# A change to a kernel

A Trainium2 kernel in raw Bass. Each change is traced through the code before it is run; then its result is given, and at the end why.

## The inputs

From the reference program:

~~~python
kernel_name = 'mk_gnn_preln_d4_gnn_r8_81ebe8'
~~~

The reference program's inputs, by name, type and shape:

~~~text
x: float32 [12500, 64]
src: int32 [212500]
dst: int32 [212500]
edge_attr_64: float32 [212500, 64]
edge_weight: float32 [212500]
L0_gnn_weight: float32 [16, 64]
L0_gnn_gamma: float32 [64]
L0_gnn_beta: float32 [64]
L1_gnn_weight: float32 [64, 64]
L1_gnn_bias: float32 [64]
L2_gnn_W1: float32 [64, 64]
L2_gnn_b1: float32 [64]
L2_gnn_W2: float32 [64, 64]
L2_gnn_b2: float32 [64]
L3_gnn_u: float32 [16, 64]
L3_gnn_W1a: float32 [128, 64]
L3_gnn_g1a: float32 [64]
L3_gnn_b1a: float32 [64]
L3_gnn_W1b: float32 [64, 64]
L3_gnn_g1b: float32 [64]
L3_gnn_b1b: float32 [64]
L3_gnn_W2a: float32 [192, 64]
L3_gnn_g2a: float32 [64]
L3_gnn_b2a: float32 [64]
L3_gnn_W2b: float32 [64, 64]
L3_gnn_g2b: float32 [64]
L3_gnn_b2b: float32 [64]
~~~

## The kernel

This version passes the check below. Parts that the changes do not touch are left out, as marked.

~~~python
from contextlib import ExitStack
import concourse.bass as bass
from concourse import mybir
F32 = mybir.dt.float32
BF16 = mybir.dt.bfloat16
I32 = mybir.dt.int32
I16 = mybir.dt.int16
ALU = mybir.AluOpType
ACT = mybir.ActivationFunctionType
AX = mybir.AxisListType.X
ENG = mybir.EngineType
P = 128
N = 12500
E = 212500
# ... lines 15 to 24 left out
TP = -(-NT // UNIT) * UNIT
ROUNDS = TP // UNIT
PAD = NP
# ... lines 28 to 45 left out
PARTS = 3 * D
# ... lines 47 to 60 left out
CB = 8
# ... lines 62 to 70 left out
BANK = 512
SPARE = NB + 2
BUCKETS = NB + 1
RW = D + 1
# ... lines 75 to 77 left out
SB = 16
Q = NB // 2
GP = 7
# ... lines 81 to 98 left out
def sems(nc, *names):
    return {n: new_semaphore(nc, n) for n in names}
# ... lines 101 to 104 left out
def allocate(nc, ctx):
# ... lines 106 to 112 left out
    m.both = arena[:, 0:BOTH]
# ... lines 114 to 143 left out
    m.reached = arena[:, at:at + 12 * P // 2].bitcast(BF16).rearrange("p (c e f) -> p c e f", c=2, e=6)
# ... lines 145 to 168 left out
    m.turned = (m.ext[:, 2 * GP * P:3 * GP * P], m.ext[:, 3 * GP * P:4 * GP * P])
# ... lines 170 to 184 left out
    m.found = tables[:, at + AIMED:at + 2 * AIMED]
# ... lines 186 to 189 left out
    m.group_ends = m.granule_no
# ... lines 191 to 224 left out
    m.row = {n: sb(f"row_{n}", [P, D]) for n in ROWS}
# ... lines 226 to 230 left out
    m.upto16, m.from16, m.ident16, m.iota16 = (sb(f"{n}16", [P, P], BF16) for n in ("upto", "from", "ident", "iota"))
# ... lines 232 to 235 left out
    m.iota_row = sb("iota_row", [P, P])
# ... lines 237 to 247 left out
    m.banks = ctx.enter_context(nc.psum_tensor("banks", [P, 8 * 512], F32))
# ... lines 249 to 300 left out
def plan_edges(nc, m, a):
    with ExitStack() as ctx:
        s = sems(nc, "src_in", "dst_in", "ew_in", "flat_in", "ends_in", "x_in", "numbers", "rows16", "rows_out",
                 "keys", "tiles", "plan_out", "plan_in", "narrow", "bias", "less", "less_act", "halved", "hist",
                 "summed", "tiles_of", "upto_known", "blank", "lane", "ended", "rows", "filled", "loaded", "u_done")
# ... lines 306 to 473 left out
        def _(pe):
# ... lines 475 to 477 left out
            nc.tensor.matmul(m.psum[1][0:NB, 0:1], hist[:, 0:NB], m.ones[:, 0:1], start=True, stop=True).then_inc(s["summed"], 1)
            pe.wait_ge(s["tiles_of"], 4)
            nc.tensor.matmul(m.psum[2][:, 0:BUCKETS], wide_tiles[0:NB, :], m.upto[0:NB, 0:BUCKETS], start=True, stop=True
                             ).then_inc(s["summed"], 1)
def layer_norm(nc, m, degrees=None, table=None, copy=None):
    with ExitStack() as ctx:
        s = sems(nc, "mean", "centred", "square", "variance", "rooted", "degree", "normed", "kept")
        centred = m.work[:, 0:NB * D].rearrange("p (b f) -> p b f", b=NB)
        h = m.h[:, :, 0:D]
        to = h if table is None else centred
# ... lines 488 to 548 left out
def after(u, n=0):
# ... lines 550 to 552 left out
def in_pairs(engine, units, body, lead=None):
# ... lines 554 to 570 left out
def node_product(nc, m, sources, weight, put, rows=None, low_beyond=False):
    with ExitStack() as ctx:
        s = sems(nc, "brought", "turned", "columns", "product", "put", "partial", "low", "kept")
        block = ctx.enter_context(nc.Block())
        @block.gpsimd
        def _(pool):
            def body(i, n):
                g = 2 * i + n
                pool.wait_ge(s["turned"], two_before(g))
                settle(pool)
                bring(nc, pool, sources, g, m.together[n]).then_inc(s["brought"], 1)
            pool.sem_inc(s["turned"], 4)
            in_pairs(pool, GROUPS, body)
        @block.tensor
        def _(pe):
            def turn(i, n):
# ... lines 587 to 589 left out
                for b, (lo, hi) in enumerate(BANKS):
# ... lines 591 to 593 left out
                    last.then_inc(s["turned"], 1)
            def multiply(i, n):
                g = 2 * i + n
                pe.wait_ge(s["put"], two_before(g))
                for b, (lo, hi) in enumerate(BANKS):
                    pe.wait_ge(s["columns"], after(g, b + 1))
                    for q in range(lo, hi):
                        to = m.psum[4 + n * 2 + b][:, (q - lo) * P:(q - lo + 1) * P]
                        last = nc.tensor.matmul(to, m.turned[n][:, q * P:(q + 1) * P], weight[:, :], start=True, stop=True)
                    last.then_inc(s["product"], 1)
            pe.sem_inc(s["columns"], 4)
            pe.sem_inc(s["put"], 4)
            in_pairs(pe, GROUPS, multiply, lead=turn)
        @block.scalar
        def _(act):
            def body(i, n):
                g = 2 * i + n
                act.wait_ge(s["product"], two_before(g))
                for b, (lo, hi) in enumerate(BANKS):
                    act.wait_ge(s["turned"], after(g, b + 1))
                    nc.scalar.activation(m.turned[n][:, lo * P:hi * P], m.psum[n * 2 + b][:, 0:(hi - lo) * P],
                                         ACT.Copy).then_inc(s["columns"], 1)
# ... lines 616 to 618 left out
        def _(dve):
            def body(i, n):
                g = 2 * i + n
                for b, (lo, hi) in enumerate(BANKS):
                    dve.wait_ge(s["product"], after(g, b + 1))
                    put(dve, s["partial"], g, b, m.psum[4 + n * 2 + b][:, 0:(hi - lo) * P]
                        .rearrange("p (b f) -> p b f", f=D)).then_inc(s["put"], 1)
# ... lines 626 to 629 left out
            if low_beyond:
                dve.wait_ge(s["low"], 1)
                dve.wait_ge(s["put"], after(GROUPS - 1, 2))
                last = rows[:, (NB - 1) * D:NB * D]
                nc.vector.tensor_scalar(last, last, low, None, ALU.add).then_inc(s["low"], 1)
        if rows is not None:
            @block.sync
            def _(sp):
                table = m.table.rearrange("(b p) f -> p b f", p=P)
                size = 2 * GP
                def store(at, ready):
                    sp.wait_ge(s["put"], ready)
# ... lines 642 to 657 left out
def put_shifted_rows_with_edges(nc, m, to):
    def put(dve, partial, g, b, rows):
        lo, hi = BANKS[b]
        has_edge = m.din[:, bass.ds(g * (2 * GP) + 2 * lo, 2 * (hi - lo))].unsqueeze(2).to_broadcast([P, 2 * (hi - lo), D])
        part = group_of(to, g, lo, hi)
        nc.vector.tensor_tensor(part, rows, row_over(m, b), ALU.add).then_inc(partial, 1)
        dve.wait_ge(partial, g * 2 + b + 1)
        return nc.vector.tensor_tensor(part, part, has_edge, ALU.mult)
    return put
def settle(engine):
    engine.nop(nofuse=True)
# ... lines 669 to 674 left out
def group(nc, engine, plan, row, k, most):
    return run_values(nc, engine, plan[32 * row:32 * row + 1, bass.ds(k, 8)], most)
def scatter_by_source(nc, m, a):
    with ExitStack() as ctx:
        s = sems(nc, "blank", "onehot", "z", "z_added", "cleared", "opened", "seeded", "marked", "ranked", "placed", "moved", "idx",
                 "scaled", "row", "hid", "counted", "below", "held")
# ... lines 681 to 684 left out
        s |= sems(nc, "filled", "rows_stored", "rows_back")
# ... lines 686 to 737 left out
        def _(dve):
            v = nc.vector
            v.memset(m.z_ring, 0.0).then_inc(s["blank"], 1)
            v.memset(out[:, :, D:RW], 1.0).then_inc(s["blank"], 1)
            v.memset(m.support[:, NB * D:SPARE * D], 0.0).then_inc(s["blank"], 1)
            dve.wait_ge(s["opened"], 1)
            v.tensor_copy(rank, m.counters[:, :]).then_inc(s["blank"], 1)
            dve.wait_ge(s["blank"], 4)
# ... lines 746 to 750 left out
            def beats(i, first, ranks):
                blocks, slots = {}, {}
                def mark(j):
                    n = i * RING + j
                    v.tensor_scalar(m.marks[:, j % 4, 0:BUCKETS], m.iota16[:, 0:BUCKETS], m.bucket[:, bass.ds(n, 1)], None, ALU.is_equal
                                    ).then_inc(s["marked"], 1)
                def place(j):
# ... lines 758 to 761 left out
                    v.scalar_tensor_tensor(m.junk[:, j % 2, 0:BUCKETS], m.iota_row[:, 0:BUCKETS], m.bucket[:, bass.ds(n, 1)],
                                           rank, ALU.is_equal, ALU.mult,
                                           accum_out=m.place[:, j % (2 * CH):j % (2 * CH) + 1]).then_inc(s["placed"], 1)
                def aim(c):
# ... lines 766 to 773 left out
                    dve.wait_ge(s["row"], i * quads + c * (CH // QUAD) + PAIRS_EARLY)
                    dve.wait_ge(s["moved"], turn + 3)
                    v.scalar_tensor_tensor(m.idx[:, to:to + CH], lane, float(TSS), tile, ALU.mult, ALU.add).then_inc(s["idx"], 1)
                def match(j):
                    k = i * RING + LAG + j
                    if (LAG + j) % 8 == 0:
                        for to, row, most in ((blocks, 0, SPARE - 1), (slots, 2, RING - 1)):
                            to.update(enumerate(group(nc, ENG.DVE, m.plan, row, k, most), j))
# ... lines 782 to 794 left out
                for j in range(first, RING + 2):
# ... lines 796 to 801 left out
                    if j >= first + 2:
# ... lines 803 to 812 left out
        def _(pe):
# ... lines 814 to 817 left out
            pe.wait_ge(s["blank"], 4)
# ... lines 819 to 830 left out
            def beats(i, first, with_pairs):
                blocks = {}
                for j in range(first, RING):
# ... lines 834 to 842 left out
                    if with_pairs and j % QUAD == 2:
# ... lines 844 to 846 left out
                        pe.wait_ge(s["row"], i * quads + n - 1 + PAIRS_EARLY)
# ... lines 848 to 861 left out
        def _(act):
            a_ = nc.scalar
            act.sem_inc(s["row"], PAIRS_EARLY)
# ... lines 865 to 869 left out
            def quad(i, first=False, last=False):
                for n in range(quads):
# ... lines 872 to 879 left out
                    for e in range(QUAD):
                        if not first or j >= 2 * CH:
                            act.wait_ge(scattered[slot + e], i * (16 * RING // (2 * CH)) + j // (2 * CH) * 16)
                        settle(act)
                        done = a_.activation(out[:, slot + e, 0:D], z[:, e * D:(e + 1) * D], ACT.Copy,
                                             scale=m.ew[:, bass.ds(t + e, 1)])
                    done.then_inc(s["scaled"], 1)
                    a_.activation(out[:, slot:slot + QUAD, REC_LANE:REC_DST + 1], m.pack[:, bass.ds(t, QUAD), :], ACT.Copy)
                    act.wait_ge(s["hid"], q + 1)
                    a_.activation(out[:, slot:slot + QUAD, REC_HID:REC_HID + D],
                                  m.psum[bank_of(n)][:, 0:QUAD * D].rearrange("p (s f) -> p s f", f=D), ACT.Copy).then_inc(s["row"], 1)
                    act.wait_ge(s["scaled"], q + 1)
                    a_.activation(z, m.zero[:, 0:1].to_broadcast([P, QUAD * D]), ACT.Copy).then_inc(s["cleared"], 1)
# ... lines 893 to 898 left out
            quad(0, first=True)
            with act.Fori(1, ROUNDS - 1) as i:
                quad(i)
            quad(ROUNDS - 1, last=True)
        @block.gpsimd
        def _(pool):
            pool.wait_ge(s["filled"], 16 * NB)
            with pool.Fori(0, ROUNDS) as i:
                for j in range(RING):
# ... lines 908 to 911 left out
                    if j % QUAD == 0:
                        pool.wait_ge(s["row"], i * quads + j // QUAD + 1 + PAIRS_EARLY)
# ... lines 914 to 919 left out
def sum_by_source(nc, m, sums):
    with ExitStack() as ctx:
        s = sems(nc, "blank", "lanes", "targets", "rest", "lo", "onehot", "room", "summed", "copied", "evacuated", "halfway", "whole")
        rec_in = ring(nc, "rec_in", DEEP)
        block = ctx.enter_context(nc.Block())
        chunks = BODY // SB
# ... lines 926 to 937 left out
        def _(sp):
            with sp.Fori(0, BODIES) as i:
                for c in range(chunks):
                    n = i * chunks + c
                    sp.wait_ge(s["summed"], n * SB + SB)
# ... lines 943 to 949 left out
        def _(dve):
            v = nc.vector
            v.memset(m.banks[:, :], 0.0).then_inc(s["blank"], 1)
            v.memset(m.lanes_sorted[:, TS:TSX], -1.0)
            v.memset(m.dst_sorted[:, TS:TSX], float(NOWHERE))
            v.tensor_copy(m.numbers16[:, :, :], m.iota_row[:, :].unsqueeze(2).to_broadcast([P, P, CB])).then_inc(s["blank"], 1)
            v.sem_inc(s["rest"], 1)
            dve.wait_ge(s["blank"], 2)
            v.sem_inc(s["evacuated"], BANK_COUNT)
            with dve.Fori(0, BODIES) as i:
                for c in range(chunks):
                    n = i * chunks + c
                    dve.wait_ge(rec_in[c % DEEP], arrived(i, c))
                    dve.wait_ge(s["summed"], n * SB + SB)
# ... lines 964 to 976 left out
        def _(pe):
            pe.sem_inc(s["summed"], early)
            with pe.Fori(0, BODIES) as i:
                for c in range(chunks):
                    n = i * chunks + c
                    for half in range(SB // CB):
                        first = n * SB + half * CB
                        banks = run_values(nc, ENG.PE, m.sorted_bank[0:1, bass.ds(first, CB)], (BANK_COUNT - 1) * BANK)
                        pe.wait_ge(s["room"], first + CB)
# ... lines 986 to 989 left out
                        for j in range(CB):
                            parts = upper[:, :, c % DEEP * SB + half * CB + j, 0:RW, 1]
                            to = m.banks[:, bass.ds(banks[j], width)].rearrange("p (n f) -> p n f", n=3)
                            nc.tensor.matmul(to, m.onehot16[:, c % DEEP, half, :, j], parts,
                                             start=False, stop=False, skip_group_check=True).then_inc(s["summed"], 1)
        @block.scalar
        def _(act):
            a = nc.scalar
            act.sem_inc(s["whole"], BANK_COUNT)
            for b in range(NB):
                if b % 8 == 0:
                    ends = bounded_values(nc, ENG.Activation, m.tiles_upto[0:1, b:min(b + 8, NB)], TS)
                act.wait_ge(s["summed"], ends[b % 8] + early)
                act.wait_ge(s["whole"], b + 1)
                settle(act)
                a.activation(m.part_sums[:, b % BANK_COUNT, :], m.banks[:, bank_of(b)], ACT.Copy).then_inc(s["copied"], 1)
                act.wait_ge(s["copied"], b + 1)
                a.activation(m.banks[:, bank_of(b)], m.zero[:, 0:1].to_broadcast([P, width]), ACT.Copy).then_inc(s["evacuated"], 1)
# ... lines 1008 to 1019 left out
def plan_targets(nc, m):
    with ExitStack() as ctx:
        s = sems(nc, "made", "turned", "numbers", "stored", "back", "clear", "known", "picked", "chosen")
# ... lines 1023 to 1027 left out
        wide, before, junk = m.both[0:NB, 10 * SPARE:10 * SPARE + P], whole(12), whole(13)
        group_no, block_of, row_of = (m.both[:, 14 * SPARE + n * KD:14 * SPARE + (n + 1) * KD] for n in range(3))
        rows_i = m.both[:, 15 * SPARE:15 * SPARE + 3 * KD].bitcast(I32).rearrange("p (r c) -> p r c", r=3)
        first, steps = whole(17), whole(18)
# ... lines 1032 to 1039 left out
        def _(dve):
# ... lines 1041 to 1060 left out
            dve.wait_ge(s["turned"], 2)
# ... lines 1062 to 1068 left out
            dve.wait_ge(s["turned"], 5)
# ... lines 1070 to 1087 left out
            dve.wait_ge(s["turned"], 6)
            link(v.tensor_copy(first, m.psum[6][:, 0:BUCKETS]))
            link(v.scalar_tensor_tensor(first, before, -float(GRAN * P), first, ALU.mult, ALU.add))
            link(v.tensor_copy(steps[:, 0:1], first[:, 0:1]))
            link(v.tensor_tensor(steps[:, 1:NB], first[:, 1:NB], first[:, 0:NB - 1], ALU.subtract))
# ... lines 1093 to 1108 left out
            for n in range(2):
                cols = slice(n * half, (n + 1) * half)
                link(v.tensor_tensor(m.group_ends[0:BUCKETS, cols], m.psum[n][0:BUCKETS, 0:half], base[0:BUCKETS, cols], ALU.subtract))
# ... lines 1112 to 1116 left out
        def _(pe):
            pe.wait_ge(s["made"], 7)
            nc.tensor.transpose(m.psum[0][0:NB, 0:NB], held[:, 0:NB], m.ident[0:NB, 0:NB]).then_inc(s["turned"], 1)
            nc.tensor.transpose(m.psum[1][0:NB, 0:NB], upto[:, 0:NB], m.ident[0:NB, 0:NB]).then_inc(s["turned"], 1)
            nc.tensor.matmul(m.psum[2][0:NB, 0:NB], held[:, 0:NB], m.upto[0:NB, 0:NB], start=True, stop=True).then_inc(s["turned"], 1)
            pe.wait_ge(s["made"], 14)
            nc.tensor.matmul(m.psum[3][:, 0:BUCKETS], wide, m.upto[0:NB, 0:BUCKETS], start=True, stop=True).then_inc(s["turned"], 1)
            nc.tensor.matmul(m.psum[5][0:NB, 0:1], m.upto[0:NB, 0:NB], need_f, start=True, stop=True).then_inc(s["turned"], 1)
            nc.tensor.matmul(m.psum[6][:, 0:BUCKETS], m.ones[0:NB, :], upto[:, 0:BUCKETS], start=True, stop=True).then_inc(s["turned"], 1)
# ... lines 1126 to 1146 left out
def split_parts(nc, m, with_lanes):
    with ExitStack() as ctx:
        s = sems(nc, "high", "rest", "middle", "low", "lanes", "lanes_out", "stored", "blank")
# ... lines 1150 to 1157 left out
        def _(dve):
            v = nc.vector
            v.memset(m.parts[:, NB:SPARE, :], 0.0).then_inc(s["blank"], 1)
# ... lines 1161 to 1167 left out
        def _(act):
            a = nc.scalar
            for n, rows in enumerate(halves):
                a.activation(part(0, rows), work[:, rows, :], ACT.Copy).then_inc(s["high"], 1)
            for n, rows in enumerate(halves):
                act.wait_ge(s["rest"], n + 1)
                a.activation(part(1, rows), rest[:, rows, :], ACT.Copy).then_inc(s["middle"], 1)
            if with_lanes:
                for n in range(0, TSX, QUAD):
                    act.wait_ge(s["lanes"], n // QUAD + 1)
                    size = min(QUAD, TSX - n)
                    a.activation(lane_rows[:, n:n + size], m.psum[n // QUAD][:, 0:size], ACT.Copy).then_inc(s["lanes_out"], 1)
        if with_lanes:
            @block.tensor
            def _(pe):
                for n in range(0, TSX, P):
                    done = nc.tensor.matmul(m.psum[n // QUAD][:, n % QUAD:n % QUAD + P], m.lanes_sorted[:, n:n + P], m.ident16[:, :],
                                            start=True, stop=True)
                    if (n + P) % QUAD == 0 or n + P == TSX:
                        done.then_inc(s["lanes"], 1)
            @block.sync
            def _(sp):
                sp.wait_ge(s["lanes_out"], -(-TSX // QUAD))
                sp.dma_start(m.lanes_dram.rearrange("(k t p) -> t k p", t=P, p=P), lane_rows.rearrange("t (k p) -> t k p", p=P)
                             ).then_inc(s["stored"], 16)
# ... lines 1193 to 1199 stand in the diff
        block = ctx.enter_context(nc.Block())
        chunks = BODY // SB
        assert chunks % 5 == 0 and chunks % 2 == 0
        records = m.sorted.rearrange("(p t) f -> p t f", p=P)
        to_dram = m.expanded2 if layer == 2 else m.expanded3
        quad = m.banks[:, :].rearrange("p (k c) -> p k c", c=BANK)
        out = m.row_out if layer == 2 else m.message
        out16 = m.row_out.rearrange("p c t f -> p (c t f)").bitcast(BF16).rearrange("p (c t f) -> p c t f", c=5, f=2 * ROW2)
        SET = 6
        FOUND = 2 * PARTS
        def sum_of(u, n):
            return quad[:, 2 * u:2 * u + 2, 0:2 * PARTS].rearrange("p k (t f) -> p k t f", f=PARTS)[:, :, :, n * D:(n + 1) * D]
        def rows_of(ring_, c, u):
            return ring_[:, c % 5, 4 * u:4 * u + 4, :].rearrange("p (k t) f -> p k t f", t=2)
        @block.sync
        def _(sp):
            def lanes(n, c):
                sp.dma_start(m.lane_rows[:, c % 5, :], m.lanes_dram[bass.ds(n * (SB * P), SB * P)].partition_broadcast(P)
                             ).then_inc(lanes_in[c % 5], 16)
            def attr(n, c):
# ... lines 1220 to 1227 stand in the diff
                settle(sp)
                sp.dma_start(to_dram[bass.ds(n * (SB * P), SB * P), :].rearrange("(t p) f -> p t f", p=P), out[:, c % 5, :, :]
                             ).then_inc(stored[c % 5], 16)
            def step(n, c, more):
                if more:
                    sp.wait_ge(s["turned"], n + 1)
                    settle(sp)
                    lanes(n + 5, c)
                if more == "all":
                    if layer == 3:
                        sp.wait_ge(s["added"], n * 4 + 4 + 4)
                        settle(sp)
                        attr(n + 5, c)
                store(n, c)
            sp.dma_start(to_dram[BLANK_ROW:BLANK_ROW + GRAN, :], m.zero[0:GRAN, 0:ROW2 if layer == 2 else ROW3]).then_inc(s["zeros"], 16)
# ... lines 1243 to 1246 left out
            with sp.Fori(0, BODIES - 1) as i:
                for c in range(chunks):
                    step(i * chunks + c, c, "all")
            for c in range(chunks):
                step((BODIES - 1) * chunks + c, c, "all" if c < chunks - 5 else "lanes" if c == chunks - 5 else "")
            for c in range(5):
                sp.wait_ge(stored[c], 16 * (TS // SB // 5))
            sp.wait_ge(s["zeros"], 16)
        @block.vector
        def _(dve):
            v = nc.vector
# ... lines 1258 to 1266 stand in the diff
                n = i * chunks + c
                dve.wait_ge(lanes_in[c % 5], i * (chunks // 5 * 16) + c // 5 * 16 + 16)
                dve.wait_ge(s["expanded"], n * 4 + 4)
                v.tensor_scalar(m.turned16[:, c % 2, :], m.lane_rows[:, c % 5, :], m.lane_no[:, :], None, ALU.is_equal
                                ).then_inc(s["turned"], 1)
            def reach(i, c):
# ... lines 1273 to 1291 stand in the diff
                dve.wait_ge(s["expanded"], k + 1 + 2 * 4)
                if u == 0:
                    dve.wait_ge(attr_in[c % 5], i * (chunks // 5 * 16) + c // 5 * 16 + 16)
                to, attr = rows_of(out, c, u), rows_of(m.attr_rows, c, u)
                v.tensor_tensor(to, sum_of(u, 0), attr, ALU.add).then_inc(s["summed"], 1)
                dve.wait_ge(s["summed"], 2 * k + 1)
                v.tensor_tensor(to, to, sum_of(u, 1), ALU.add).then_inc(s["summed"], 1)
                dve.wait_ge(s["summed"], 2 * k + 2)
                v.tensor_tensor(to, to, sum_of(u, 2), ALU.add).then_inc(s["added"], 1)
            def body(i, first):
                for c in range(chunks):
                    if first and c == 0:
                        turn(i, c)
# ... lines 1305 to 1317 stand in the diff
            if layer == 2:
                dve.wait_ge(s["taken"], TS // SB * 2 + 2)
                dve.wait_ge(s["found"], 1)
                v.scalar_tensor_tensor(m.found, m.granule_no, float(GRAN), m.found, ALU.mult, ALU.add).then_inc(s["found"], 1)
                dve.wait_ge(s["found"], 2)
                v.tensor_scalar(m.granule, m.found, float(BLANK_ROW), None, ALU.min)
        @block.tensor
        def _(pe):
            parts = m.parts.rearrange("p b f -> p (b f)")
            with pe.Fori(0, BODIES) as i:
                for c in range(chunks):
                    n = i * chunks + c
                    pe.wait_ge(s["turned"], n + 1)
                    for u in range(4):
                        k = n * 4 + u
                        if u % 2 == 0:
# ... lines 1334 to 1344 stand in the diff
                                                    m.turned16[:, c % 2, (4 * u + j) * P:(4 * u + j + 1) * P],
                                                    parts[:, bass.ds(numbers[4 * (u % 2) + j] * PARTS, PARTS)], start=True, stop=True)
                        if layer == 2 and u % 2:
                            for e in range(SET // 2):
                                g = u // 2 * (SET // 2) + e
                                if e == 0:
                                    pe.wait_ge(s["reached"], n * SET + g + SET // 2)
                                done = nc.tensor.matmul(quad[:, 2 * u + 1, FOUND + 3 * e:FOUND + 3 * e + 3],
                                                        m.reached[0:BUCKETS, c % 2, g, :],
                                                        m.group_steps[0:BUCKETS, bass.ds(n * SET + g, 1), :].rearrange("p e n -> p (e n)"),
                                                        start=True, stop=True)
                        done.then_inc(s["expanded"], 1)
        @block.scalar
        def _(act):
            a = nc.scalar
            def body(i, first):
                for c in range(chunks):
                    n = i * chunks + c
                    if layer == 2 and (not first or c >= 5):
                        act.wait_ge(stored[c % 5], i * (chunks // 5 * 16) + c // 5 * 16)
                    for u in range(4):
                        if layer == 3:
# ... lines 1367 to 1378 stand in the diff
        if layer == 2:
            @block.gpsimd
            def _(pool):
                def body(i, first):
                    for c in range(chunks):
                        if not first or c >= 5:
                            pool.wait_ge(stored[c % 5], i * (chunks // 5 * 16) + c // 5 * 16)
                        settle(pool)
                        nc.gpsimd.tensor_copy(m.row_out[:, c % 5, :, DST2:DST2 + 1],
                                              m.dst_sorted[:, bass.ds((i * chunks + c) * SB, SB)].unsqueeze(2)).then_inc(s["dst"], 1)
                body(0, True)
                with pool.Fori(1, BODIES) as i:
                    body(i, False)
                pool.wait_ge(s["reached"], TS // SB * SET)
                nc.gpsimd.iota(m.granule_no, pattern=[[P, AIMED]], base=0, channel_multiplier=1,
                               allow_small_or_imprecise_dtypes=True).then_inc(s["found"], 1)
def sum_by_target(nc, m, a, layer):
    with ExitStack() as ctx:
        s = sems(nc, "blank", "known", "lanes", "rest", "lo", "onehot", "aimed", "room", "summed", "copied", "evacuated",
# ... lines 1398 to 1403 left out
        width = PARTS + 1 if layer == 2 else PARTS
# ... lines 1405 to 1412 left out
        used = FIRST_ATTR + PARTS if layer == 2 else width
# ... lines 1414 to 1419 left out
        row = ROW2 if layer == 2 else ROW3
# ... lines 1421 to 1462 left out
        def _(dve):
            v = nc.vector
            v.memset(m.banks[:, :], 0.0).then_inc(s["blank"], 1)
            v.sem_inc(s["rest"], 1)
            dve.wait_ge(s["blank"], 1)
# ... lines 1468 to 1474 left out
            def add_bias(block_no):
                at = flat_x[:, bass.ds(block_no * D, SHARE * D)].rearrange("p (b f) -> p b f", f=D)
                v.tensor_tensor(at, at, m.row["l1_bias"][:, :].unsqueeze(1).to_broadcast([P, SHARE, D]), ALU.add)
# ... lines 1478 to 1497 left out
            with dve.Fori(0, BODIES_D) as i:
                if layer == 2:
                    add_bias(i * SHARE)
                for c in range(BODY_D):
# ... lines 1502 to 1505 left out
                    dve.wait_ge(s["summed"], n * SB + SB + early - 2 * SB)
# ... lines 1507 to 1525 left out
            dve.wait_ge(s["summed"], early + TD)
            dve.wait_ge(s["grammed"], 3 + 2 * BODIES_D * BODY_D if layer == 2 else 2 + BODIES_D * BODY_D)
            v.tensor_tensor(total[:, :, 0:D], sums[:, :, 0:D], sums[:, :, D:2 * D], ALU.add).then_inc(s["halfway"], 1)
            if layer == 2:
                v.tensor_copy(total[:, :, D:RW], sums[:, :, PARTS:PARTS + 1])
            dve.wait_ge(s["halfway"], 1)
            v.tensor_tensor(total[:, :, 0:D], total[:, :, 0:D], sums[:, :, 2 * D:PARTS], ALU.add).then_inc(s["whole"], 1)
# ... lines 1533 to 1535 left out
        def _(pe):
            pe.sem_inc(s["grammed"], 3 if layer == 2 else 2)
            pe.sem_inc(s["summed"], early)
            with pe.Fori(0, BODIES_D) as i:
                for c in range(BODY_D):
# ... lines 1541 to 1547 left out
                    for j in range(SB):
# ... lines 1549 to 1553 left out
                        nc.tensor.matmul(to, onehot[:, c % 2, j // CB, :, j % CB], values,
                                         start=False, stop=False, skip_group_check=True).then_inc(s["summed"], 1)
# ... lines 1556 to 1562 left out
                    for half in range(2):
# ... lines 1564 to 1566 left out
                        for j in range(CB):
                            to = m.banks[:, bass.ds(banks[2 * half + j // GRAN] + FIRST_ATTR, PARTS)].rearrange("p (n f) -> p n f", n=3)
# ... lines 1569 to 1572 left out
        def _(act):
            a_ = nc.scalar
            for b in range(NB):
# ... lines 1576 to 1579 left out
                act.wait_ge(s["summed"], ends[b % 8] + early)
# ... lines 1581 to 1584 left out
                a_.activation(sums[:, b, :], m.banks[:, bank:bank + width], ACT.Copy).then_inc(s["copied"], 1)
                if layer == 2:
                    if b >= 2:
                        act.wait_ge(attr_out[b % 2], b // 2 * 16)
                    a_.activation(m.attr_parts[b % 2], m.banks[:, bank + FIRST_ATTR:bank + used], ACT.Copy).then_inc(s["attr_copied"], 1)
                    act.wait_ge(s["attr_copied"], b + 1)
                    act.dma_start(m.attr_sums[:, b * PARTS:(b + 1) * PARTS], m.attr_parts[b % 2]).then_inc(attr_out[b % 2], 16)
                act.wait_ge(s["copied"], b + 1)
                a_.activation(m.banks[:, bank:bank + used], m.zero[:, 0:1].to_broadcast([P, used]), ACT.Copy).then_inc(s["evacuated"], 1)
# ... lines 1594 to 1597 left out
        def _(pool):
            with pool.Fori(0, BODIES_D) as i:
                for c in range(BODY_D):
                    n = i * BODY_D + c
                    pool.wait_ge(s["aimed"], n + 1)
                    for g in range(groups):
                        pool.wait_ge(s["summed"], n * SB + g * GRAN + GRAN)
                        settle(pool)
                        at = (c % deep * SB + g * GRAN) * row
                        to = (ring2 if layer == 2 else m.ring3)[:, at:at + GRAN * row]
# ... lines 1608 to 1610 left out
def gather_by_source(nc, m):
    with ExitStack() as ctx:
        s = sems(nc, "blank", "taken", "onehot", "summed", "added", "sum", "message", "gram_done", "copied", "aimed")
# ... lines 1614 to 1618 left out
        SLOTS = 5 * CB
        gathered = ring(nc, "gathered", SLOTS)
        chunks = BODY // CB
# ... lines 1622 to 1635 left out
        def _(dve):
            v = nc.vector
            v.sem_inc(s["sum"], SLOTS)
            v.sem_inc(s["added"], SLOTS)
            v.memset(m.sums, 0.0).then_inc(s["blank"], 1)
            v.memset(slots[:, :, D:RW], 1.0).then_inc(s["blank"], 1)
            v.tensor_copy(lanes, m.iota_row[:, :]).then_inc(s["copied"], 1)
# ... lines 1643 to 1646 left out
            def prepare(i, c):
# ... lines 1648 to 1650 left out
                v.tensor_tensor(hid_of(c), rec[:, tiles(c), REC_HID:REC_HID + D], scale.unsqueeze(1).to_broadcast([P, CB, D]),
                                ALU.mult).then_inc(s["taken"], 1)
                dve.wait_ge(s["summed"], n * CB + (SLOTS - 3 * CB))
# ... lines 1654 to 1656 left out
                dve.wait_ge(s["taken"], n + 1)
# ... lines 1658 to 1661 left out
            def add_block(i, j, blocks):
                k = i * BODY + j
                dve.wait_ge(s["summed"], ahead(k, SLOTS))
                dve.wait_ge(s["added"], k + SLOTS)
                rows = m.both[:, bass.ds(blocks[j] * RW, RW)]
                v.tensor_tensor(rows[:, 0:D], rows[:, 0:D], m.psum[j % 4][:, 0:D], ALU.add).then_inc(s["added"], 1)
# ... lines 1668 to 1680 left out
        def _(pe):
            pe.sem_inc(s["summed"], SLOTS)
            nc.tensor.matmul(m.psum[GRAM][0:D, 0:RW], m.zero[:, 0:D], m.zero[:, 0:RW], start=True, stop=False, skip_group_check=True)
            pe.wait_ge(s["blank"], 2)
            with pe.Fori(0, BODIES) as i:
                for j in range(BODY):
                    k, c = i * BODY + j, j // CB
                    pe.wait_ge(s["message"], k + 1)
                    row = slots[:, j % SLOTS, :]
                    nc.tensor.matmul(m.psum[GRAM][0:D, 0:RW], row[:, 0:D], row, start=False, stop=False, skip_group_check=True)
                    if j % CB == 0:
                        pe.wait_ge(s["onehot"], i * chunks + c + 1)
                    pe.wait_ge(s["added"], ahead(k - 4, SLOTS))
                    nc.tensor.matmul(m.psum[j % 4][:, 0:D], m.onehot8[:, c % 4, j % CB, :], row[:, 0:D],
                                     start=True, stop=True).then_inc(s["summed"], 1)
# ... lines 1696 to 1698 left out
        def _(act):
            with act.Fori(0, BODIES) as i:
                for j in range(BODY):
                    act.wait_ge(s["sum"], ahead(i * BODY + j, SLOTS))
                    row = slots[:, j % SLOTS, 0:D]
                    nc.scalar.activation(row, row, ACT.Relu).then_inc(s["message"], 1)
            act.wait_ge(s["gram_done"], 1)
            nc.scalar.activation(m.gram[:, 0:RW], m.psum[GRAM][0:D, 0:RW], ACT.Copy)
        @block.gpsimd
        def _(pool):
            with pool.Fori(0, BODIES) as i:
                for j in range(BODY):
                    if j % CB == 0:
                        pool.wait_ge(s["aimed"], i * chunks + j // CB + 1)
                    pool.wait_ge(s["summed"], i * BODY + j + 1)
# ... lines 1714 to 1720 left out
def load_parameters(sp, m, a, loaded):
# ... lines 1722 to 1733 left out
    for name, frm in rows.items():
        n += load(m.row[name][:, :], frm.partition_broadcast(P))
# ... lines 1736 to 1745 left out
def take_stats(nc, dve, to, m, g, b, done, ready):
    lo, hi = BANKS[b]
    v = nc.vector
    first, n = (g * GP + lo) * P, (hi - lo) * P
    dve.wait_ge(done, ready)
    settle(dve)
    if (g + 1, hi) == (GROUPS, GP):
        v.bn_stats(stats_of(m, 2 * g + b)[0:D, :], to[0:D, first:first + n])
        v.bn_stats(stats_of(m, 2 * g + b)[D:P, :], to[D:P, first:first + n - P + LAST])
    else:
        v.bn_stats(stats_of(m, 2 * g + b), to[:, first:first + n])
def columns_of(nc, m, terms, to, func=ACT.Copy, bias=None, stats=False):
# ... lines 1758 to 1760 left out
    with ExitStack() as ctx:
        s = sems(nc, "brought", "turned", "columns", "product", "put")
# ... lines 1763 to 1767 left out
        def _(pool):
            def body(i, n):
                u, g, t = place(i, n)
                pool.wait_ge(s["turned"], two_before(u))
                settle(pool)
                bring(nc, pool, terms[t][0], g, m.together[n]).then_inc(s["brought"], 1)
            pool.sem_inc(s["turned"], 4)
            in_pairs(pool, units, body)
        @block.tensor
        def _(pe):
            def turn(i, n):
# ... lines 1779 to 1781 left out
                for b, (lo, hi) in enumerate(BANKS):
# ... lines 1783 to 1785 left out
                    last.then_inc(s["turned"], 1)
            def multiply(i, n):
# ... lines 1788 to 1790 left out
                if t == 0:
                    pe.wait_ge(s["put"], two_before(g) if T == 1 else after(g))
                for b, (lo, hi) in enumerate(BANKS):
                    pe.wait_ge(s["columns"], after(u, b + 1))
                    nc.tensor.matmul(m.psum[out_bank(n) + b][:, 0:(hi - lo) * P], terms[t][1][:, :],
                                     m.turned[n][:, lo * P:hi * P], start=t == 0, stop=t == T - 1).then_inc(s["product"], 1)
            pe.sem_inc(s["columns"], 4)
            pe.sem_inc(s["put"], 4)
            in_pairs(pe, units, multiply, lead=turn)
        @block.scalar
        def _(act):
# ... lines 1802 to 1804 left out
            def copy(i, n):
# ... lines 1806 to 1808 left out
                for b, (lo, hi) in enumerate(BANKS):
                    act.wait_ge(s["turned"], after(u, b + 1))
                    if terms[t][1] is None:
                        settle(act)
                    a.activation(part(g, lo, hi) if terms[t][1] is None else m.turned[n % 2][:, lo * P:hi * P],
                                 m.psum[n % 2 * 2 + b][:, 0:(hi - lo) * P], ACT.Copy).then_inc(s["columns"], 1)
            def finish(i, n):
# ... lines 1816 to 1818 left out
                for b, (lo, hi) in enumerate(BANKS):
                    act.wait_ge(s["product"], after(u, b + 1))
                    settle(act)
                    a.activation(part(g, lo, hi), m.psum[out_bank(n) + b][:, 0:(hi - lo) * P], func, **kw).then_inc(s["put"], 1)
            act.sem_inc(s["product"], 4)
            in_pairs(act, units, finish, lead=copy)
        if stats:
            @block.vector
            def _(dve):
                for g in range(GROUPS):
                    for b in range(len(BANKS)):
                        take_stats(nc, dve, to, m, g, b, s["put" if terms[0][1] is not None else "columns"], after(g, b + 1))
def product_of_columns(nc, m, frm, weight, to, bias=None, norm=None, stats=False):
    with ExitStack() as ctx:
        s = sems(nc, "product", "put", "normed")
        block = ctx.enter_context(nc.Block())
        @block.tensor
        def _(pe):
            def body(i, n):
                g = 2 * i + n
                pe.wait_ge(s["put"], two_before(g))
# ... lines 1840 to 1845 left out
            pe.sem_inc(s["put"], 4)
# ... lines 1847 to 1849 left out
        def _(act):
            kw = {} if bias is None else {"bias": bias[:, :]}
            def body(i, n):
                g = 2 * i + n
                for b, (lo, hi) in enumerate(BANKS):
                    act.wait_ge(s["product"], after(g, b + 1))
                    settle(act)
                    nc.scalar.activation(to[:, bass.ds(g * (GP * P) + lo * P, (hi - lo) * P)],
                                         m.psum[n * 2 + b][:, 0:(hi - lo) * P],
                                         ACT.Copy if bias is None else ACT.Identity, **kw).then_inc(s["put"], 1)
# ... lines 1860 to 1866 left out
        if stats:
            @block.vector
            def _(dve):
                for g in range(GROUPS):
                    for b in range(len(BANKS)):
                        take_stats(nc, dve, to, m, g, b, s["put"], after(g, b + 1))
def add_columns(nc, m, frm, norm=None, out=None):
    with ExitStack() as ctx:
        s = sems(nc, "brought", "turned", "put", "stored")
        block = ctx.enter_context(nc.Block())
        if norm is None:
            @block.gpsimd
            def _(pool):
                def body(i, n):
                    g = 2 * i + n
                    pool.wait_ge(s["turned"], two_before(g))
                    settle(pool)
                    nc.gpsimd.tensor_copy(m.together[n], frm[:, bass.ds(g * (GP * P), GP * P)]).then_inc(s["brought"], 1)
                pool.sem_inc(s["turned"], 4)
                in_pairs(pool, GROUPS, body)
        else:
            @block.scalar
            def _(act):
                def body(i, n):
                    g = 2 * i + n
                    act.wait_ge(s["turned"], two_before(g))
# ... lines 1893 to 1895 left out
                act.sem_inc(s["turned"], 4)
                in_pairs(act, GROUPS, body)
        if out is not None:
            @block.sync
            def _(sp):
                for g in range(GROUPS):
                    lo, hi = 2 * GP * g, min(2 * GP * (g + 1), NB - 1)
                    sp.wait_ge(s["put"], after(g, 2))
# ... lines 1904 to 1907 left out
        def _(pe):
            def body(i, n):
                g = 2 * i + n
                pe.wait_ge(s["put"], two_before(g))
                pe.wait_ge(s["brought"], g + 1)
                for b, (lo, hi) in enumerate(BANKS):
# ... lines 1914 to 1916 left out
                    last.then_inc(s["turned"], 1)
            pe.sem_inc(s["put"], 4)
            in_pairs(pe, GROUPS, body)
        @block.vector
        def _(dve):
            def body(i, n):
                g = 2 * i + n
                for b, (lo, hi) in enumerate(BANKS):
                    dve.wait_ge(s["turned"], after(g, b + 1))
                    x = group_of(m.x, g, lo, hi)
                    nc.vector.tensor_tensor(x, x, m.psum[n * 2 + b][:, 0:(hi - lo) * P].rearrange("p (b f) -> p b f", f=D),
                                            ALU.add).then_inc(s["put"], 1)
            in_pairs(dve, GROUPS, body)
def batch_norm(nc, m, gamma, beta):
    with ExitStack() as ctx:
        s = sems(nc, "step", "folded", "rooted")
        chunks = GROUPS * len(BANKS)
# ... lines 1934 to 1971 left out
def finish_second_layer(nc, m):
    with ExitStack() as ctx:
        s = sems(nc, "step", "rooted")
# ... lines 1975 to 2017 left out
def norm_of_edge_input(nc, m):
    with ExitStack() as ctx:
        s = sems(nc, "step", "ready", "brought", "group", "sums", "kept", "turned", "scaled", "formed",
# ... lines 2021 to 2036 left out
        def _(dve):
# ... lines 2038 to 2044 left out
            for g in range(GROUPS):
# ... lines 2046 to 2050 left out
                v.tensor_tensor(to, to, parts[:, :, 2 * D:PARTS], ALU.add).then_inc(s["attr_summed"], 1)
            dve.wait_ge(s["sums"], 1)
            v.tensor_copy(sums, m.psum[0][0:RW, 0:P]).then_inc(s["kept"], 1)
            dve.wait_ge(s["turned"], 1)
# ... lines 2055 to 2098 left out
            nc.tensor.transpose(m.psum[1][:, 0:RW], sums, m.ident[0:RW, 0:RW]).then_inc(s["turned"], 1)
# ... lines 2100 to 2145 left out
def gnn_stack(nc, a, out):
    with ExitStack() as ctx:
        m = allocate(nc, ctx)
        first = m.sums[:, 0:NB * RW].rearrange("p (b f) -> p b f", f=RW)
# ... lines 2150 to 2197 left out
def kernel(**inputs):
# ... lines 2199 to 2208 left out
    src, dst = (np.pad(np.asarray(inputs[name]), (0, TP * P - E), constant_values=PAD) for name in ("src", "dst"))
# ... lines 2210 to 2233 left out
    row, col = np.meshgrid(place, place, indexing="ij")
# ... lines 2235 to 2242 left out
~~~

## The check

Each version is built for the chip and then run in the instruction-level simulator with its race detector on. The run must end, and the outputs must be finite and agree with the reference within bounds. A version can fail by a data race, a semaphore race, a deadlock, NaN or inf, wrong values, a read of memory that it has not written, or a refusal by the build. The simulator fills memory that was never written with NaN and refuses most reads of bytes that still belong to an earlier tile.

## Change 1, to the kernel above

~~~diff
--- before.py
+++ after.py
@@ -1193,7 +1193,7 @@
                 sp.wait_ge(s["stored"], 16)
 def expand_by_source(nc, m, layer):
     with ExitStack() as ctx:
-        s = sems(nc, "blank", "turned", "expanded", "put_act", "put_dve", "dst", "summed", "added", "row", "reached", "found", "taken", "zeros")
+        s = sems(nc, "blank", "turned", "expanded", "put", "dst", "summed", "added", "row", "reached", "found", "taken", "zeros")
         lanes_in = ring(nc, "lanes_in", 5)
         attr_in = ring(nc, "attr_in", 5)
         stored = ring(nc, "stored", 5)
@@ -1220,8 +1220,7 @@
                 sp.dma_start(m.attr_rows[:, c % 5, :, :], records[:, bass.ds(n * SB, SB), REC_ATTR:REC]).then_inc(attr_in[c % 5], 16)
             def store(n, c):
                 if layer == 2:
-                    sp.wait_ge(s["put_act"], n * 2 + 2 + 2)
-                    sp.wait_ge(s["put_dve"], n * 2 + 2 + 2)
+                    sp.wait_ge(s["put"], n * 4 + 4 + 4)
                     sp.wait_ge(s["dst"], n + 1)
                 else:
                     sp.wait_ge(s["row"], n * 4 + 4)
@@ -1258,9 +1257,7 @@
             if layer == 2:
                 v.memset(out16[:, :, :, PARTS:PARTS + 2].rearrange("p c t f -> p (c t) f"), 1.0).then_inc(s["blank"], 1)
                 v.memset(out16[:, :, :, PARTS + 4:2 * ROW2].rearrange("p c t f -> p (c t) f"), 0.0).then_inc(s["blank"], 1)
-                dve.wait_ge(s["blank"], 2)
             v.sem_inc(s["expanded"], 2 * 4)
-            v.sem_inc(s["put_dve"], 2)
             v.sem_inc(s["taken"], 2)
             v.sem_inc(s["added"], 4)
             def turn(i, c):
@@ -1273,19 +1270,14 @@
                 n = i * chunks + c
                 dve.wait_ge(s["expanded"], n * 4 + 4)
                 for e in range(SET):
-                    v.tensor_scalar(m.reached[0:BUCKETS, c % 2, e, :], m.iota_row[0:BUCKETS, :], m.group_ends[0:BUCKETS, bass.ds(n * SET + e, 1)],
+                    v.tensor_scalar(m.reached[0:BUCKETS, c % 2, e, :], m.iota16[0:BUCKETS, :], m.group_ends[0:BUCKETS, bass.ds(n * SET + e, 1)],
                                     None, ALU.is_ge).then_inc(s["reached"], 1)
             def take(i, c, u):
                 n = i * chunks + c
+                dve.wait_ge(s["expanded"], n * 4 + u + 1 + 2 * 4)
                 v.tensor_reduce(m.found[:, bass.ds(n * SET + u // 2 * (SET // 2), SET // 2)],
                                 quad[:, 2 * u + 1, FOUND:FOUND + 3 * (SET // 2)].rearrange("p (e n) -> p e n", n=3), AX, ALU.add
                                 ).then_inc(s["taken"], 1)
-            def put(i, c, u):
-                n = i * chunks + c
-                dve.wait_ge(s["expanded"], n * 4 + u + 1 + 2 * 4)
-                to = rows_of(out16, c, u)[:, :, :, 0:PARTS]
-                v.tensor_copy(to, quad[:, 2 * u:2 * u + 2, 0:2 * PARTS].rearrange("p k (t f) -> p k t f", f=PARTS)).then_inc(s["put_dve"], 1)
-                take(i, c, u)
             def add(i, c, u):
                 n = i * chunks + c
                 k = n * 4 + u
@@ -1305,13 +1297,13 @@
                     turn(i, c + 1)
                     if layer == 2:
                         reach(i, c)
-                    if not first or c >= 5:
+                    if layer == 3 and (not first or c >= 5):
                         dve.wait_ge(stored[c % 5], i * (chunks // 5 * 16) + c // 5 * 16)
                     for u in range(4):
                         if layer == 3:
                             add(i, c, u)
                         elif u % 2:
-                            put(i, c, u)
+                            take(i, c, u)
             body(0, True)
             with dve.Fori(1, BODIES) as i:
                 body(i, False)
@@ -1334,11 +1326,10 @@
                             numbers = run_values(nc, ENG.PE, m.sorted_block[:, bass.ds(n * SB + 4 * u, 8)], NB)
                         if layer == 3:
                             pe.wait_ge(s["added"], k + 1)
-                        elif u % 2:
-                            pe.wait_ge(s["put_dve"], n * 2 + u // 2 + 1)
-                            pe.wait_ge(s["taken"], n * 2 + u // 2 + 1)
                         else:
-                            pe.wait_ge(s["put_act"], n * 2 + u // 2 + 1)
+                            pe.wait_ge(s["put"], k + 1)
+                            if u % 2:
+                                pe.wait_ge(s["taken"], n * 2 + u // 2 + 1)
                         settle(pe)
                         for j in range(4):
                             done = nc.tensor.matmul(quad[:, 2 * u + j // 2, j % 2 * PARTS:(j % 2 + 1) * PARTS],
@@ -1367,12 +1358,14 @@
                             act.wait_ge(s["added"], n * 4 + u + 1 + 4)
                             rows = out[:, c % 5, 4 * u:4 * u + 4, :]
                             a.activation(rows, rows, ACT.Relu).then_inc(s["row"], 1)
-                        elif u % 2 == 0:
+                        else:
                             act.wait_ge(s["expanded"], n * 4 + u + 1 + 2 * 4)
                             a.activation(rows_of(out16, c, u)[:, :, :, 0:PARTS],
                                          quad[:, 2 * u:2 * u + 2, 0:2 * PARTS].rearrange("p k (t f) -> p k t f", f=PARTS),
-                                         ACT.Copy).then_inc(s["put_act"], 1)
-            act.sem_inc(s["put_act"], 2)
+                                         ACT.Copy).then_inc(s["put"], 1)
+            if layer == 2:
+                act.wait_ge(s["blank"], 2)
+                act.sem_inc(s["put"], 4)
             body(0, True)
             with act.Fori(1, BODIES) as i:
                 body(i, False)
~~~

### Trace

1. Hunks in order.
- Semaphores: `put_act` and `put_dve` become one `put`.
- `store`, layer 2: two waits become `put >= n*4+4+4`.
- DVE prologue: `wait_ge(s["blank"], 2)` and the seed `put_dve` 2 go.
- `reach`: in0 changes from `m.iota_row` (F32) to `m.iota16` (BF16).
- `take` gains its own wait on `expanded`; DVE's `put` is removed.
- DVE body: the wait on `stored` is now layer 3 only, and odd `u` calls `take`.
- PE: `put >= k+1` for every `u`, plus `taken` for odd `u`.
- ACT: it evacuates every `u`, and in layer 2 waits for `blank` 2 and then seeds `put` with 4.
- Memory touched: all 8 PSUM banks through `quad`, `row_out`/`out16`, `reached` and `found`.

2. Does any old name remain? The printed uses of `put_act` and `put_dve` in the store, PE, DVE and ACT are all replaced. In layer 3 nobody waits on `put`: the store waits on `row` and PE on `added`. The name change closes there.

3. Store counts. The seed is 4 and ACT adds one per `u`. For n=0 the wait is 8 = 4 + 4 copies, so all four groups of chunk 0 have landed. For n=1 it is 12. For a last chunk n it is 4n+8 against a total of 4 + 4(n+1), which is equal. Every wait is reachable and none is early.

4. Are the constant columns filled before a store? The two memsets each increment `blank`. ACT executes `act.wait_ge(s["blank"], 2)` before `act.sem_inc(s["put"], 4)`, so a `put` of 8 implies both memsets finished. ACT writes columns `0:PARTS`, while the memsets write `PARTS:PARTS+2` and `PARTS+4:2*ROW2`. These ranges are disjoint. DVE itself reads none of the blanked bytes afterwards in layer 2, so the removed DVE wait had only the store to protect, and ACT's wait now carries it.

5. Can startup lock? PE's first unit needs `turned` 1 and `put` 1. DVE issues the memsets, then seeds, then `turn(0)`, whose wait on `expanded` is `>= 4` against a seed of 8. ACT needs only the two memsets before its seed. All first waits are met. `reach` at n=0 needs 4, and `turn(i, 1)` needs `expanded >= 8`, which the seed meets. PE's odd groups wait for `reached`, which `reach` supplies before `take` waits. No cycle appears.

6. PSUM reuse by PE. Unit k rewrites banks 2u and 2u+1, last filled by k-4. ACT's copy of k-4 brings `put` to 4 + (k-4) + 1 = k+1, exactly the wait. For k=4 this is 5: the seed and the copy of unit 0. For k=5 it is 6, and `taken >= 1*2+0+1 = 3` is the seed 2 plus the take of (n=0, u=1). For u=3, n=1, `taken >= 4` covers the take of (0, 3). Neither reader can lose its data to PE, in a middle trip or the last.

7. `out16` reuse. DVE's loop no longer writes `out16` in layer 2, so its dropped `stored` wait leaves no writer unguarded. ACT keeps `act.wait_ge(stored[c % 5], ...)` before its four copies. Pool has its own such wait before the `DST2` column.

8. `reach` with `m.iota16`. `m.iota16` is a separate `[P, P]` BF16 buffer, already compared with a per-partition scalar in `mark`. Its lane numbers 0 to 127 fit bf16's 8 significant bits exactly, and VectorE computes in fp32, so `is_ge` against `group_ends` does not change. Rows `0:BUCKETS` start at the same partition in both inputs. The buffer's writer is in a part left out, but `mark` consumes it earlier. `reached[c % 2]` is rewritten after `expanded >= n*4+4`, which less the seed of 8 is 4(n-1) real units, so chunk n-2's readers are done.

9. What runs beside the new ACT copy for odd `u`? At n=0, u=1 PE finishes unit k=1 and `expanded` reaches 8+2 = 10. ACT waits for n*4+u+1+8 = 10, then reads `quad[:, 2 * u:2 * u + 2, 0:2 * PARTS]`, banks 2 and 3. DVE's `take` also waits for 10, then reads `quad[:, 2 * u + 1, FOUND:FOUND + 3 * (SET // 2)]`, bank 3. With `FOUND = 2 * PARTS` the columns are disjoint, but the bank and all four quadrants are the same.

10. Is there an order between these two reads? ACT waits for `stored` and `expanded`; `take` waits only for `expanded`. ACT never waits for `taken`, DVE never waits for `put` in layer 2. PE's waits on both lie after both reads, so they order PE and not the two readers. Before the change the odd copy and `take` were on one queue, DVE, while ACT touched only the banks of even `u`: 0, 1, 4, 5. DVE had 2, 3, 6, 7. That separation is now lost.

11. Do two reads count? The Trainium skill's PSUM page states that ScalarE and VectorE reading one bank × quadrant at once raise `PSUM_COLLISION`, disjoint columns included, with wrong data for the readers; it asks for a semaphore guard by bank. The same meeting recurs at u=3 on bank 7 and in every chunk: at n=1, u=1 both wait for 14. Both engines are released by the same increment whenever neither is behind, though a late DVE may miss the overlap. ACT's read of bank 2 precedes bank 3 within its access pattern, which can shift the moment but orders nothing.

12. Remaining places. The tail waits for `taken >= TS // SB * 2 + 2`, equal to the seed plus two per chunk, then reads `found`. `sum_of` and layer 3 are unaffected, as ACT there only runs Relu on SBUF.

13. Weighing. Counts, seeds, buffer reuse and values all hold. What stays open is bank 2u+1 at odd `u`, read by ACT and DVE on one release with nothing between them. It is met first in chunk 0, u=1. The remaining doubt is whether a read against a read in one bank is reported when the words are disjoint. The forecast is a PSUM bank conflict.

Verdict before the run: it fails with a data race (chance of passing: 36 in 100).

### Result

The version failed with a data race.

~~~text
PsumBankConflict: PSUM bank conflict (core 0): Activation READ(banks) and the earlier DVE READ(banks) both use PSUM bank 3, partitions 0-31, and nothing orders them: the earlier instruction is DVE instruction #8132 and engine Activation is only synchronized with DVE instructions through #8128.
Prior Instruction I-25642 : DVE TensorReduce wait:S[expanded_177]>=10 out=[dt.float32@edge_tables_set+5012:[[8024, 128], [1, 3]]] in=[dt.float32@banks_set+1920:[[4096, 128], [3, 3], [1, 3]]] op=AluOpType.add axis=AxisListType.X  update:S[taken_185]++1
Current Instruction I-29145 : ACT Activation wait:S[expanded_177]>=10 out=[dt.bfloat16@arena_set+34432:[[62208, 128], [224, 4], [1, 192]]] in=[dt.float32@banks_set+1024:[[4096, 128], [512, 2], [1, 384]], 0, 1, 0] func=ActivationFunctionType.Copy  update:S[put_178]++1
~~~

## Trying a fix

Steps 9 to 11 found it: bank 3 is chunk 0, u=1, and the DVE TensorReduce and ACT Activation both wait for `expanded` 10. `take` must wait for ACT's copy through `put`, which also keeps ACT free of a wait on DVE.

~~~diff
--- before.py
+++ after.py
@@ -1276,4 +1276,5 @@
                 n = i * chunks + c
                 dve.wait_ge(s["expanded"], n * 4 + u + 1 + 2 * 4)
+                dve.wait_ge(s["put"], n * 4 + u + 1 + 4)
                 v.tensor_reduce(m.found[:, bass.ds(n * SET + u // 2 * (SET // 2), SET // 2)],
                                 quad[:, 2 * u + 1, FOUND:FOUND + 3 * (SET // 2)].rearrange("p (e n) -> p e n", n=3), AX, ALU.add
~~~

At n=0, u=1 the new wait is 6: seed 4 plus the copies of units 0 and 1, so ACT leaves bank 3 before DVE reads it. The same count guards bank 7 and every chunk. The new risk is a cycle through `stored`, but that wait needs only chunk n-5, whose copies and turns are past. A fault hidden behind the first remains possible, though step 8 covers the other new operand. Chance of passing: 90 in 100.

The patched version passed the check.

The run confirms the added `put` wait in the simulator; the patched version was not run on a chip. The patch cures the fault and gives up the overlap of `take` with ACT's copy of the same odd unit. The fix's "keeps ACT free of a wait on DVE" is too wide: ACT still has `act.wait_ge(s["blank"], 2)`, which DVE's memsets raise; what holds is that the patch adds no wait on `taken` to ACT's copies. The forecast's trust in step 8 rests in part on left-out lines.

## Why change 1 failed

The deciding rule is in the message and in the Trainium skill's PSUM page: two engines must not access one bank and quadrant together, reads and disjoint columns included. In the passing kernel the odd copy and `take` both stood on DVE's queue. On the chip an overlap raises `PSUM_COLLISION`, and readers mostly get wrong data, so a run can be harmed (not run).

The trace in hindsight. The forecast before the run was right. Steps 9 and 10 decided it and hold. The result settles step 13's doubt: a read against a read in disjoint columns of one bank is reported. Step 8 rested in part on left-out lines, the writer of `m.iota16` and the order of the passes; the patched version, which adds only a wait, passed, so that read does no harm in the simulator.

To carry over. When a PSUM evacuation moves to another engine, list what every other engine, the old one first, still reads or writes in the same bank and quadrant. Require an order between the two accesses, by a direct wait or a chain of waits, even if both only read and their columns are disjoint.
